# A change to a kernel

A Trainium2 kernel in Tile for eight cores. Each change is traced through the code before it is run; then its result is given, and at the end why.

## The inputs

From the reference program:

~~~python
kernel_name = 'mk_flamingo_gated_d1_seqx_r4_3bbf6c'
~~~

The reference program's inputs, by name, type and shape, before any split over the cores:

~~~text
x: bfloat16 [16, 256, 256]
ctx_1024: bfloat16 [16, 256, 256]
g_xattn: bfloat16 [1]
g_ffn: bfloat16 [1]
L0_xattn_Wq: bfloat16 [256, 256]
L0_xattn_bq: bfloat16 [256]
L0_xattn_Wk: bfloat16 [256, 256]
L0_xattn_bk: bfloat16 [256]
L0_xattn_Wv: bfloat16 [256, 256]
L0_xattn_bv: bfloat16 [256]
L0_xattn_Wo: bfloat16 [256, 256]
L0_xattn_bo: bfloat16 [256]
L0_ffn_w_router: bfloat16 [256, 8]
L0_ffn_w1: bfloat16 [8, 256, 512]
L0_ffn_w3: bfloat16 [8, 256, 512]
L0_ffn_w2: bfloat16 [8, 512, 256]
L0_ffn_ws1: bfloat16 [256, 512]
L0_ffn_ws3: bfloat16 [256, 512]
L0_ffn_ws2: bfloat16 [512, 256]
~~~

## The kernel

This version passes the check below.

~~~python
import math
from concourse import mybir
import concourse.bass as bass
from concourse.replica_groups import get_cc_xor_peer_info
dt = mybir.dt
AF = mybir.ActivationFunctionType
ALU = mybir.AluOpType
AX = mybir.AxisListType
BF, F32 = dt.bfloat16, dt.float32
WIDTH = ((128,) * 8, (128, 112, 96, 88, 80, 72, 64, 56))
START = [[sum(row[:i]) for i in range(9)] for row in WIDTH]
UNSAFE_SQ = (4.0 * 60.0) ** 2
NTANH = 2
WARM = {"w0": (6, 512)}
COLD = (0, 2, 3, 4, 5, 6, 7, 9, 12, 13, 14)
ENG = {'H00': 'a', 'H01': 'a', 'H02': 'a', 'H03': 'a', 'H04': 'v', 'H05': 'a', 'H06': 'v', 'H07': 'v', 'H10': 'a', 'H11': 'v', 'H12': 'v', 'H13': 'v', 'H14': 'v', 'H15': 'v', 'H16': 'a', 'H17': 'v', 'Wk': 'v', 'Wq': 'v', 'Wv': 'a', 'ct0': 'a', 'ct1': 'a', 'ga00': 'aa', 'ga01': 'aa', 'ga10': 'aa', 'ga11': 'aa', 'gt00': 'a', 'gt01': 'a', 'gt10': 'v', 'gt11': 'a', 'kp00': 'a', 'kp01': 'a', 'kp10': 'v', 'kp11': 'a', 'pc0': 'a', 'pc1': 'a', 'pc2': 'a', 'pc3': 'a', 'qp00h0': 'v', 'qp00h1': 'a', 'qp01h0': 'a', 'qp01h1': 'v', 'qp1h0': 'v', 'qp1h1': 'v', 'xt00': 'a', 'xt01': 'v', 'xt1': 'v'}
ORDER = """
w0 xl00 ct0 ct0 xl00 bias xl01 xl00 Wk Wv Wv Wq Wk xt00 xt00 bias Wq xl11 kp01 xl11 qp00h1 kp00 xl10 qp00h0 ct1 kp01
xl01 qp00h1 vp0 qp00h1 qp00h0 S3 xl01 S2 kp00 vp0 xt01 ct1 vp0 gates kp10 xt01 qp00h0 Wo S2 kp10 xl11 qp01h0 S1 gates
qp01h1 S3 Wo qp01h0 bounds PV2 qp01h1 S1 xl10 vp1 S0 xl10 qp01h0 S4 PV1 gates qp01h1 kp11 S0 xt1 kp11 PV3 PV0 bounds
xr00 vp1 vp1 xt1 S7 nm0 qp1h0 qp1h0 S4 qp1h1 S5 pa0 qp1h1 pa0 S6 bounds S7 PV4 xr10 pb0 S5 S6 bounds xr01 PV7 qp1h0 S9
qp1h1 PV5 pb0 PV6 S9 pb0 S10 bounds nm1 pa1 pa1 S11 S10 bounds pb1 S11 S8 bounds S8 pb0 PV9 pb1 pc0 S15 pb1 pc0 bounds
PV11 PV10 pb1 PV8 nm2 pc1 S12 S15 pc0 pc0 pc1 pc1 S14 S12 PV15 S14 pc1 rt0 pa2 rt0 pa2 S13 sg00 S13 rt0 PV12 sg00 gb00
gb00 gb00 PV13 PV14 gb01 gb00 sg01 gt00 fl0 gb01 sg01 xr11 pb2 gt00 gb01 ga00 sg00 ga00 rt0 gb01 ga00 sg01 pb2 pb2 gt01
ga01 ga01 nm3 pb2 ga01 G00 rt0 pc2 G00 pa3 G01 pa3 pc2 pc2 G00 pc2 gs0 gt01 pb3 gs0 G01 G04 H00 sh0 G04 pb3 pb3 G01 G04
pb3 H00 G05 pc3 G05 fl1 G05 pc3 G02 pc3 H01 C00 pc3 H01 rt1 G03 fl0 G02 H05 rt1 G02 sg10 rt1 G03 G03 sg10 so1 H05 sg10
so1 H02 G07 G07 H02 gb10 gb10 H03 H03 C01 G07 gb10 G06 C02 ft C03 gb11 gb11 G06 H04 G06 ft sg11 gb11 H06 H04 gb10 ga10
fl0 ft rt1 C04 C05 H06 fl1 sg11 H07 ft ga10 gt10 gb11 sg11 ft ga10 rt1 gt10 ga11 so1 G11 C06 ga11 ga11 G11 G10 G10 gs1
G11 G13 H07 gs1 ft H11 G14 G13 C07 G10 G12 H10 G13 FIN0 G14 G14 ft sh1 G12 H11 G12 H13 ft H12 H10 G16 G16 H14 G16 G15
H12 C10 G17 C11 G15 G17 gt11 H13 gt11 G15 H14 C12 H15 H15 G17 C13 H16 H16 C14 H17 fl1 C15 H17 C16 C17
"""
def input_shard_spec():
    ax = ("core_a", "core_b", "hbm")
    return {"x": (ax, None, None), "ctx_1024": (ax, None, None)}
def kernel(tc, ins, outs):
    nc = tc.nc
    x, ctx, out = ins["x"], ins["ctx_1024"], outs[0]
    w = {k[3:]: v for k, v in ins.items() if k.startswith("L0_")}
    with (
        tc.sbuf_pool(name="cst", bufs=1) as C,
        tc.sbuf_pool(name="wk", bufs=3) as W,
        tc.sbuf_pool(name="wr", bufs=1) as WR,
        tc.sbuf_pool(name="ws", bufs=5) as WS,
        tc.psum_pool(name="ps2", bufs=2) as P2,
        tc.psum_pool(name="ps3", bufs=3) as P3,
        tc.psum_pool(name="ps1", bufs=1) as P1,
    ):
        ones = C.tile([128, 128], BF, name="ones")
        nc.vector.memset(ones[:], 1.0)
        zrow = C.tile([128, 512], BF, name="zrow")
        nc.vector.memset(zrow[:], 0.0)
        ident = C.tile([128, 128], BF, name="ident")
        nc.gpsimd.affine_select(out=ident[:], in_=ones[:], compare_op=ALU.is_equal, fill=0.0, base=0,
                                pattern=[[-1, 128]], channel_multiplier=1)
        mhalf = C.tile([128, 2], F32, name="mhalf")
        nc.vector.memset(mhalf[:], -0.5)
        wn = {nm: C.tile([128, 2, 256], BF, name=nm + "_n") for nm in ("Wk", "Wq", "Wv", "Wo")}
        x_sb = C.tile([128, 2, 2, 256], BF, name="x_sb")
        c_sb = C.tile([128, 2, 2, 256], BF, name="c_sb")
        def ldw(eng, nm):
            eng.dma_start(out=wn[nm][:], in_=w["xattn_" + nm][:, :].rearrange("(t p) d -> p t d", p=128))
        def ldc(eng, b):
            eng.dma_start(out=c_sb[:, b], in_=ctx[b].rearrange("(t p) d -> p t d", p=128))
        def ldx(eng, g):
            eng.dma_start(out=x_sb[:, g], in_=x[:, g * 128:(g + 1) * 128, :].rearrange("b p d -> p b d"))
        bqr = C.tile([1, 256], BF, name="bqr")
        bvb = C.tile([128, 256], BF, name="bvb")
        bob = C.tile([128, 256], BF, name="bob")
        gx = C.tile([128, 2], BF, name="gx")
        wr = C.tile([128, 2, 8], BF, name="wr")
        ldx(nc.sync, 0)
        ldc(nc.scalar, 0)
        ldw(nc.sync, "Wk")
        ldw(nc.scalar, "Wq")
        warm = C.tile([128, 2], F32, name="warm")
        nc.scalar.activation(warm[:], mhalf[:], AF.Exp)
        nc.sync.dma_start(out=bqr[:], in_=w["xattn_bq"][None, :])
        ldw(nc.sync, "Wv")
        nc.sync.dma_start(out=bvb[:], in_=w["xattn_bv"][None, :].to_broadcast([128, 256]))
        ldc(nc.sync, 1)
        ldx(nc.sync, 1)
        nc.sync.dma_start(out=gx[:, 0:1], in_=ins["g_xattn"][None, :].to_broadcast([128, 1]))
        nc.sync.dma_start(out=gx[:, 1:2], in_=ins["g_ffn"][None, :].to_broadcast([128, 1]))
        ldw(nc.sync, "Wo")
        nc.sync.dma_start(out=bob[:], in_=w["xattn_bo"][None, :].to_broadcast([128, 256]))
        nc.sync.dma_start(out=wr[:], in_=w["ffn_w_router"][:, :].rearrange("(k p) e -> p k e", p=128))
        w1 = C.tile([128, 9, 2, 512], BF, name="w1")
        w3 = C.tile([128, 9, 2, 512], BF, name="w3")
        w2 = C.tile([128, 9, 4, 256], BF, name="w2")
        ws1, ws3, ws2 = w1[:, 8], w3[:, 8], w2[:, 8]
        nc.sync.dma_start(out=ws1, in_=w["ffn_ws1"][:, :].rearrange("(k p) h -> p k h", p=128))
        nc.sync.dma_start(out=ws3, in_=w["ffn_ws3"][:, :].rearrange("(k p) h -> p k h", p=128))
        nc.sync.dma_start(out=ws2, in_=w["ffn_ws2"][:, :].rearrange("(k p) d -> p k d", p=128))
        for e in range(8):
            nc.sync.dma_start(out=w1[:, e], in_=w["ffn_w1"][e].rearrange("(k p) h -> p k h", p=128))
            nc.sync.dma_start(out=w3[:, e], in_=w["ffn_w3"][e].rearrange("(k p) h -> p k h", p=128))
            nc.sync.dma_start(out=w2[:, e], in_=w["ffn_w2"][e].rearrange("(k p) d -> p k d", p=128))
        pm = P1.tile([128, 512], F32, name="pm", tag="o")
        def warm_pe(n, cols=512):
            for _ in range(n):
                nc.tensor.matmul(pm[:, 0:cols], ones[:], zrow[:, 0:cols], start=True, stop=True)
        V = C.tile([128, 2, 2, 16, 17], BF, name="V")
        nc.gpsimd.memset(V[:, :, :, :, 16:17], 1.0)
        hb = C.tile([128, 8], BF, name="hb")
        with nc.allow_low_precision("sums of zeros and a single one"):
            nc.vector.tensor_reduce(hb[:], ident[:].rearrange("p (j d) -> p j d", d=16), axis=AX.X, op=ALU.add)
        mcol = C.tile([128, 2], F32, name="mcol")
        nc.vector.tensor_reduce(mcol[:], hb[:].rearrange("p (i r) -> p r i", r=2), axis=AX.X, op=ALU.add)
        ltri = C.tile([128, 128], BF, name="ltri")
        nc.gpsimd.affine_select(out=ltri[:], in_=ones[:], compare_op=ALU.is_gt, fill=0.0, base=0,
                                pattern=[[1, 128]], channel_multiplier=-1)
        iota1 = C.tile([128, 128], BF, name="iota1")
        nc.gpsimd.iota(iota1[:], pattern=[[1, 128]], base=1, channel_multiplier=0, allow_small_or_imprecise_dtypes=True)
        bcol = C.tile([128, 2], F32, name="bcol")
        tg = C.tile([128, 2], F32, name="tg")
        rare = []
        def wk():
            return WR if rare else W
        def pmt(shape, dtype, name):
            if not rare:
                return P3.tile(shape, dtype, name=name, tag="m")
            flat = rare[0][:, 0:math.prod(shape[1:])]
            if len(shape) == 2:
                return flat
            return flat.rearrange("p (a b) -> p a b", a=shape[1])
        def tr(dst, src):
            if rare:
                nc.tensor.matmul(dst, src, ident[:], start=True, stop=True)
            else:
                nc.tensor.transpose(dst, src, ident[:])
        def copy(eng, dst, src):
            if eng == "a":
                nc.scalar.copy(dst, src)
            else:
                nc.vector.tensor_copy(dst, src)
        tbo = C.tile([128, 256], F32, name="tbo")
        tg3 = C.tile([128, 3], F32, name="tg3")
        wT = {nm: C.tile([128, 2, 256], BF, name=nm + "_T") for nm in wn}
        wkT, wqT, wvT, woT = (wT[nm] for nm in ("Wk", "Wq", "Wv", "Wo"))
        def warm(n, cols):
            warm_pe(n, cols)
            yield
        def wtrans(nm, eng):
            pt = pmt([128, 2, 2, 128], BF, name="pt")
            for k in range(2):
                for r in range(2):
                    tr(pt[:, k, r, :], wn[nm][:, r, k * 128:(k + 1) * 128])
            yield
            src = pt[:].rearrange("p k r f -> p k (r f)")
            if nm == "Wo":
                nc.vector.tensor_scalar(woT[:], src, tg[:, 0:1], None, ALU.mult)
            else:
                copy(eng, wT[nm][:], src)
            yield
        def ctrans(b, eng):
            pt = pmt([128, 2, 2, 128], BF, name="pt")
            for t in range(2):
                for k in range(2):
                    tr(pt[:, k, t, :], c_sb[:, b, t, k * 128:(k + 1) * 128])
            yield
            copy(eng, cT[:, b], pt[:].rearrange("p k r f -> p k (r f)"))
            yield
        def bias():
            for h in range(2):
                nc.tensor.matmul(pm[:, h:h + 1], bqr[:, h * 128:(h + 1) * 128], ones[0:1, 0:1], start=True, stop=True)
            yield
            nc.vector.tensor_copy(bcol[:], pm[:, 0:2])
            yield
        def gates():
            nc.scalar.activation(tg[:], gx[:], AF.Tanh)
            yield
            for i, s in enumerate((1.0 / 3.0, 1.0 / 6.0, 2.0 / 3.0)):
                nc.gpsimd.tensor_scalar(tg3[:, i:i + 1], tg[:, 1:2], s, None, ALU.mult)
            yield
            nc.gpsimd.tensor_scalar(tbo[:], bob[:], tg[:, 0:1], None, ALU.mult)
            yield
        def resid(g, b):
            nc.gpsimd.tensor_tensor(xb[:, g, b, :], tbo[:], x_sb[:, g, b, :], ALU.add)
            yield
        def layernorm(src, dst):
            st = wk().tile([128, 6], F32, name="st", tag="st")
            mv = wk().tile([128, 2], F32, name="mv", tag="mv", bufs=4)
            nc.vector.bn_stats(st[:], src)
            nc.vector.bn_aggr(mv[:], st[:])
            ve = wk().tile([128, 1], F32, name="ve", tag="ve")
            nc.vector.tensor_scalar(ve[:], mv[:, 1:2], 1e-5, None, ALU.add)
            yield
            rs = wk().tile([128, 1], F32, name="rs", tag="rs", bufs=4)
            nc.gpsimd.tensor_tensor(rs[:], ve[:], mhalf[:, 0:1], ALU.pow)
            yield
            nc.vector.tensor_scalar(dst, src, mv[:, 0:1], rs[:], ALU.subtract, ALU.mult)
            yield
        def xln(g, b):
            yield from layernorm(x_sb[:, g, b], xn[:, g, b])
        kT = C.tile([128, 2, 2, 256], BF, name="kT")
        qr = C.tile([128, 2, 2, 256], BF, name="qr")
        qT = C.tile([128, 2, 2, 2, 2, 128], BF, name="qT")
        xn = C.tile([128, 2, 2, 256], BF, name="xn")
        cT = C.tile([128, 2, 2, 256], BF, name="cT")
        xnT = C.tile([128, 2, 2, 256], BF, name="xnT")
        def kproj(b, h, eng):
            pp = pmt([128, 256], F32, name="pp")
            for k in range(2):
                nc.tensor.matmul(pp[:], wkT[:, k, h * 128:(h + 1) * 128], cT[:, b, k, :], start=k == 0, stop=k == 1)
            yield
            copy(eng, kT[:, b, h], pp[:])
            yield
        def vproj(b):
            pp = pmt([128, 2, 256], F32, name="pp")
            for t in range(2):
                for k in range(2):
                    nc.tensor.matmul(pp[:, t, :], cT[:, b, k, t * 128:(t + 1) * 128], wvT[:, k, :], start=k == 0, stop=k == 1)
            yield
            for t in range(2):
                nc.vector.tensor_tensor(V[:, b, t, :, 0:16], pp[:, t].rearrange("p (h d) -> p h d", d=16),
                                        bvb[:].rearrange("p (h d) -> p h d", d=16), ALU.add)
                yield
        def xtrans(g, bs, eng):
            n = len(bs)
            pt = pmt([128, 2, n * 128], BF, name="pt")
            for i, b in enumerate(bs):
                for k in range(2):
                    tr(pt[:, k, i * 128:(i + 1) * 128], xn[:, g, b, k * 128:(k + 1) * 128])
            yield
            copy(eng, xnT[:, g, :, bs[0] * 128:(bs[0] + n) * 128], pt[:])
            yield
        def qproj(g, bs, h, eng):
            n = len(bs) * 128
            cols = slice(bs[0] * 128, bs[0] * 128 + n)
            pp = pmt([128, n], F32, name="pp")
            for k in range(2):
                nc.tensor.matmul(pp[:], wqT[:, k, h * 128:(h + 1) * 128], xnT[:, g, k, cols], start=k == 0, stop=k == 1)
            yield
            if eng == "a":
                nc.scalar.activation(qr[:, g, h, cols], pp[:], AF.Identity, bias=bcol[:, h:h + 1])
            else:
                nc.vector.tensor_scalar(qr[:, g, h, cols], pp[:], bcol[:, h:h + 1], None, ALU.add)
            yield
            for par in range(2):
                nc.vector.tensor_scalar(qT[:, g, par, h].rearrange("p b t -> p (b t)")[:, cols], qr[:, g, h, cols],
                                        mcol[:, par:par + 1], None, ALU.mult)
            yield
        x2 = C.tile([128, 2, 2, 256], F32, name="x2")
        xb = C.tile([128, 2, 2, 256], F32, name="xb")
        xn2 = C.tile([128, 2, 2, 256], BF, name="xn2")
        xn2T = C.tile([128, 2, 2, 256], BF, name="xn2T")
        pos, pTs = {}, {}
        def S(j, keep_warm):
            g, b, h, ip = j // 8, (j // 4) % 2, (j // 2) % 2, 2 * (j % 2)
            ps = P2.tile([128, 2, 2, 2, 128], F32, name="ps", tag="s")
            if keep_warm:
                nc.tensor.matmul(ps[:, 0].rearrange("p a b c -> p (a b c)"), ones[:], zrow[:], start=True, stop=True)
            for kc in range(2):
                for i in range(2):
                    r = 32 * (ip + i)
                    nc.tensor.matmul(ps[:, i, kc], kT[r:r + 32, b, h, kc * 128:(kc + 1) * 128],
                                     qT[r:r + 32, g, :, h, b, :], start=True, stop=True)
            yield
            pT = wk().tile([128, 2, 2, 2, 128], BF, name="pT", tag="pT", bufs=4)
            nc.scalar.activation(pT[:], ps[:], AF.Exp, scale=0.25)
            pTs[j] = pT
            yield
        def PV(j):
            b, h, ip = (j // 4) % 2, (j // 2) % 2, 2 * (j % 2)
            if j // 4 not in pos:
                pos[j // 4] = P1.tile([128, 16, 17], F32, name="po", tag="o")
            po, pT = pos[j // 4], pTs[j]
            for i in range(2):
                for par in range(2):
                    hd = h * 8 + 2 * (ip + i) + par
                    for kc in range(2):
                        nc.tensor.matmul(po[:, hd, :], pT[:, i, kc, par, :], V[:, b, kc, hd, :], start=kc == 0, stop=kc == 1)
            yield
        ons, oTs = {}, {}
        def norm(u):
            po = pos[u]
            rec = wk().tile([128, 16], F32, name="rec", tag="rec")
            nc.vector.reciprocal(rec[:], po[:, :, 16])
            on = wk().tile([128, 256], BF, name="on", tag="on")
            nc.vector.tensor_tensor(on[:].rearrange("p (h d) -> p h d", d=16), po[:, :, 0:16],
                                    rec[:].unsqueeze(2).to_broadcast([128, 16, 16]), ALU.mult)
            ons[u] = on
            yield
        def post1a(u):
            g, b = u // 2, u % 2
            on = ons[u]
            pt = pmt([128, 256], BF, name="pt")
            for k in range(2):
                tr(pt[:, k * 128:(k + 1) * 128], on[:, k * 128:(k + 1) * 128])
            yield
            oT = wk().tile([128, 256], BF, name="oT", tag="oT")
            nc.vector.tensor_copy(oT[:], pt[:])
            oTs[u] = oT
            yield
        def post1b(u):
            g, b = u // 2, u % 2
            oT = oTs[u]
            pw = pmt([128, 256], F32, name="pw")
            for k in range(2):
                nc.tensor.matmul(pw[:], oT[:, k * 128:(k + 1) * 128], woT[:, k, :], start=k == 0, stop=k == 1)
            yield
            nc.vector.tensor_tensor(x2[:, g, b, :], pw[:], xb[:, g, b, :], ALU.add)
            yield from layernorm(x2[:, g, b, :], xn2[:, g, b, :])
        lgs = [C.tile([128, 2, 8], F32, name=f"lg{g}") for g in range(2)]
        def post2(u, eng):
            g, b = u // 2, u % 2
            pt2 = pmt([128, 2, 128], BF, name="pt2")
            for k in range(2):
                tr(pt2[:, k, :], xn2[:, g, b, k * 128:(k + 1) * 128])
            yield
            copy(eng, xn2T[:, g, :, b * 128:(b + 1) * 128], pt2[:])
            yield
            pl = pmt([128, 8], F32, name="pl")
            for k in range(2):
                nc.tensor.matmul(pl[:], xn2T[:, g, k, b * 128:(b + 1) * 128], wr[:, k, :], start=k == 0, stop=k == 1)
            yield
            nc.vector.tensor_copy(lgs[g][:, b, :], pl[:])
            yield
        M = C.tile([128, 2, 2, 8], BF, name="M")
        cwb = C.tile([128, 2, 2, 8], BF, name="cwb")
        rks = [C.tile([128, 2, 8], F32, name=f"rk{g}") for g in range(2)]
        cw2 = C.tile([128, 2, 9], F32, name="cw2")
        onr = C.tile([128, 2, 256], BF, name="onr")
        csort = C.tile([128, 2, 8], F32, name="csort")
        ctop = C.tile([128, 2, 8], F32, name="ctop")
        which = C.tile([128, 2, 8, 8], F32, name="which")
        eidx = C.tile([1, 2, 8], dt.int32, name="eidx")
        efl = C.tile([128, 2, 8], F32, name="efl")
        rss = C.tile([128, 2, 2, 8], F32, name="rss")
        cws = C.tile([128, 2, 2, 8], BF, name="cws")
        width = C.tile([128, 2, 8], F32, name="width")
        nc.gpsimd.memset(width[:, 0], WIDTH[0][0] + 0.75)
        for i in range(8):
            nc.gpsimd.memset(width[:, 1, i:i + 1], WIDTH[1][i] + 0.75)
        etab = C.tile([128, 9], F32, name="etab")
        turns = C.tile([1, 1], dt.int32, name="turns")
        code = C.tile([1, 2], dt.int32, name="code")
        codes = [None, None]
        frac = C.tile([128, 9], F32, name="frac")
        nc.gpsimd.iota(frac[:], pattern=[[1, 9]], base=0, channel_multiplier=0, allow_small_or_imprecise_dtypes=True)
        unsafe = C.tile([1, 1], F32, name="unsafe")
        def bounds():
            sqk = C.tile([128, 2, 2, 256], BF, name="sqk")
            sqq = C.tile([128, 2, 2, 256], BF, name="sqq")
            for b in range(2):
                nc.gpsimd.tensor_tensor(sqk[:, b], kT[:, b], kT[:, b], ALU.mult)
                yield
            for g in range(2):
                nc.gpsimd.tensor_tensor(sqq[:, g], qr[:, g], qr[:, g], ALU.mult)
                yield
            pb = pmt([128, 2, 8, 8], F32, name="pb")
            for i, sq in enumerate((sqk, sqq)):
                for j in range(8):
                    nc.tensor.matmul(pb[:, i, j, :], sq[:, j // 4, (j // 2) % 2, (j % 2) * 128:(j % 2 + 1) * 128], hb[:], start=True, stop=True)
            yield
            mk = wk().tile([128, 2], BF, name="mk", tag="mk")
            nc.vector.tensor_reduce(mk[:], pb[:].rearrange("p i j h -> p i (j h)"), axis=AX.X, op=ALU.max)
            yield
            pk = pmt([1, 2, 128], F32, name="pk")
            for i in range(2):
                nc.tensor.matmul(pk[:, i, :], mk[:, i:i + 1], ident[:], start=True, stop=True)
            yield
            kk = wk().tile([1, 2], F32, name="kk", tag="kk")
            nc.vector.tensor_reduce(kk[:], pk[:], axis=AX.X, op=ALU.max)
            nc.vector.tensor_scalar(unsafe[:], kk[:, 0:1], kk[:, 1:2], UNSAFE_SQ, ALU.mult, ALU.is_gt)
            nc.vector.tensor_scalar(unsafe[:], unsafe[:], 16.0, None, ALU.mult)
            yield
        def order(g):
            nc.vector.max(ctop[:, g], csort[:, g])
            nc.vector.tensor_tensor(which[:, g], csort[:, g].unsqueeze(1).to_broadcast([128, 8, 8]),
                                    ctop[:, g].unsqueeze(2).to_broadcast([128, 8, 8]), ALU.is_equal)
            by = which[:, g].unsqueeze(1).to_broadcast([128, 2, 8, 8])
            tmp = wk().tile([128, 2, 8, 8], F32, name="tmp", tag="tmp", bufs=1)
            nc.vector.tensor_tensor(tmp[:], rks[g][:].unsqueeze(2).to_broadcast([128, 2, 8, 8]), by, ALU.mult)
            nc.vector.tensor_reduce(rss[:, g], tmp[:], axis=AX.X, op=ALU.add)
            yield
            tmp = wk().tile([128, 2, 8, 8], F32, name="tmp", tag="tmp", bufs=1)
            nc.vector.tensor_tensor(tmp[:, 0], which[:, g], frac[:, 0:8].unsqueeze(1).to_broadcast([128, 8, 8]), ALU.mult)
            nc.vector.tensor_reduce(efl[:, g], tmp[:, 0], axis=AX.X, op=ALU.add)
            nc.vector.tensor_copy(eidx[:, g], efl[0:1, g])
            yield
            tmp = wk().tile([128, 2, 8, 8], F32, name="tmp", tag="tmp", bufs=1)
            nc.vector.tensor_tensor(tmp[:], cwb[:, g].unsqueeze(2).to_broadcast([128, 2, 8, 8]),
                                    which[:, g].unsqueeze(1).to_broadcast([128, 2, 8, 8]), ALU.mult)
            with nc.allow_low_precision("one nonzero term"):
                nc.vector.tensor_reduce(cws[:, g], tmp[:], axis=AX.X, op=ALU.add)
            yield
        every = [[C.tile([128, 8, 256], BF, name=f"every{g}{b}") for b in range(2)] for g in range(2)]
        def flags(g):
            for half in every[g]:
                nc.gpsimd.memset(half[:], 0.0)
            yield
            cf = wk().tile([1, 8], F32, name="cf", tag="cf")
            nc.vector.tensor_tensor(cf[:], (ctop if g else csort)[0:1, g], width[0:1, g], ALU.is_gt)
            if g:
                nc.vector.scalar_tensor_tensor(cf[:], frac[0:1, 0:8], 1.0, cf[:], ALU.add, ALU.mult)
            cs = wk().tile([1, 1], F32, name="cs", tag="cs")
            nc.vector.tensor_reduce(cs[:], cf[:], axis=AX.X, op=ALU.max if g else ALU.add)
            nc.vector.tensor_tensor(cs[:], cs[:], unsafe[:], ALU.add)
            nc.vector.tensor_copy(code[:, g:g + 1], cs[:])
            yield
            codes[g] = nc.values_load(code[0:1, g:g + 1], min_val=0, max_val=24)
            yield
        def run(gen):
            for _ in gen:
                pass
        def overflow(g):
            if g == 0:
                run(order(0))
            nc.vector.tensor_copy(etab[:, 0:8], efl[:, g])
            tmp = wk().tile([128, 2, 8], F32, name="tmp", tag="tmp", bufs=1)
            nc.vector.tensor_tensor(tmp[:], rss[:, g], width[:, g].unsqueeze(1).to_broadcast([128, 2, 8]), ALU.is_gt)
            nc.vector.tensor_tensor(tmp[:], tmp[:], cws[:, g], ALU.mult)
            nc.vector.tensor_scalar(cw2[:, :, 0:8], tmp[:], tg3[:, 2:3], None, ALU.mult)
            nc.vector.tensor_copy(turns[:], code[:, g:g + 1])
        def redo(g, big):
            kf = kT[:].rearrange("p b h t -> p (b h t)")
            vf, of = V[:].rearrange("p b k h d -> p (b k h d)"), onr[:].rearrange("p b d -> p (b d)")
            qf, hbf = qr[:, g].rearrange("p h t -> p (h t)"), wk().tile([128, 8], F32, name="hbf", tag="ex")
            nc.vector.tensor_copy(hbf[:], hb[:])
            with tc.For_i(0, 2) as b:
                ps, pt = rare[0][:, 0:256], rare[0][:, 256:512].rearrange("p (k f) -> p k f", k=2)
                with tc.For_i(0, 2) as h:
                    po = big[:, 0, 0:17]
                    kh = wk().tile([128, 256], BF, name="kh", tag="kh", bufs=1)
                    qh = wk().tile([128, 128], BF, name="qh", tag="qh", bufs=1)
                    vh = wk().tile([128, 2, 136], BF, name="vh", tag="vh", bufs=1)
                    oh = wk().tile([128, 128], F32, name="oh", tag="oh", bufs=1)
                    nc.vector.tensor_copy(kh[:], kf[:, bass.ds(h * 256 + b * 512, 256)])
                    nc.vector.tensor_copy(qh[:], qf[:, bass.ds(h * 256 + b * 128, 128)])
                    for k in range(2):
                        nc.vector.tensor_copy(vh[:, k], vf[:, bass.ds(h * 136 + b * 544 + k * 272, 136)])
                    with tc.For_i(0, 8) as j:
                        q1 = wk().tile([128, 128], BF, name="q1", tag="q1", bufs=1)
                        nc.vector.tensor_scalar(q1[:], qh[:], hbf[:, bass.ds(j, 1)], None, ALU.mult)
                        nc.tensor.matmul(ps, q1[:], kh[:], start=True, stop=True)
                        mx = wk().tile([128, 1], F32, name="mx", tag="mx")
                        nc.vector.tensor_reduce(mx[:], ps, axis=AX.X, op=ALU.max)
                        nc.vector.tensor_scalar(mx[:], mx[:], -0.25, None, ALU.mult)
                        pe = wk().tile([128, 256], BF, name="pe", tag="on")
                        nc.scalar.activation(pe[:], ps, AF.Exp, bias=mx[:], scale=0.25)
                        for k in range(2):
                            tr(pt[:, k], pe[:, k * 128:(k + 1) * 128])
                        pT = wk().tile([128, 2, 128], BF, name="pTr", tag="oT")
                        nc.vector.tensor_copy(pT[:], pt)
                        v1 = wk().tile([128, 2, 17], BF, name="v1", tag="v1", bufs=1)
                        nc.vector.tensor_copy(v1[:], vh[:, :, bass.ds(j * 17, 17)])
                        for k in range(2):
                            nc.tensor.matmul(po, pT[:, k], v1[:, k], start=k == 0, stop=k == 1)
                        rec = wk().tile([128, 1], F32, name="rec", tag="rec")
                        nc.vector.reciprocal(rec[:], po[:, 16:17])
                        nc.vector.tensor_scalar(oh[:, bass.ds(j * 16, 16)], po[:, 0:16], rec[:], None, ALU.mult)
                    nc.vector.tensor_copy(of[:, bass.ds(h * 128 + b * 256, 128)], oh[:])
            for b in range(2):
                u = 2 * g + b
                ons[u] = onr[:, b]
                run(post1a(u))
                run(post1b(u))
                run(post2(u, "v"))
            run(route(g))
            nc.vector.tensor_scalar(cw2[:, :, 0:8], cwb[:, g], tg3[:, 2:3], None, ALU.mult)
            nc.vector.tensor_copy(cw2[:, :, 8:9], tg3[:, 0:1].unsqueeze(1).to_broadcast([128, 2, 1]))
            nc.vector.tensor_copy(etab[:], frac[:])
            nc.vector.memset(turns[:], 9)
            nc.vector.memset(accs[g][:], 0.0)
        def dense(g, i, big):
            w1f, w3f = (wt[:].rearrange("p e k h -> p (e k h)") for wt in (w1, w3))
            w2f, cwf = w2[:].rearrange("p e c d -> p (e c d)"), cw2[:].rearrange("p t e -> p (t e)")
            py2 = rare[0][:].rearrange("p (t f) -> p t f", t=2)
            eint = wk().tile([1, 1], dt.int32, name="eint", tag="eint")
            nc.vector.tensor_copy(eint[:], etab[0:1, bass.ds(i, 1)])
            e = nc.tensor.value_load(eint[0:1, 0:1], min_val=0, max_val=8)
            hs = wk().tile([128, 4, 256], BF, name="hs", tag="hs", bufs=2)
            for cp in range(2):
                p = big[:].rearrange("p w (c f) -> p w c f", c=2)
                for wi, wf in enumerate((w1f, w3f)):
                    for ci in range(2):
                        c = cp * 2 + ci
                        for k in range(2):
                            nc.tensor.matmul(p[:, wi, ci, :], wf[:, bass.ds(e * 1024 + (k * 512 + c * 128), 128)], xn2T[:, g, k, :],
                                             start=k == 0, stop=k == 1)
                run(act_mul(hs[:, cp * 2:cp * 2 + 2, :], p[:, 0], p[:, 1], [128, 2, 256], False, None))
            for t in range(2):
                py = py2[:, t]
                for c in range(4):
                    nc.tensor.matmul(py, hs[:, c, t * 128:(t + 1) * 128], w2f[:, bass.ds(e * 1024 + c * 256, 256)], start=c == 0, stop=c == 3)
                nc.vector.scalar_tensor_tensor(x2[:, g, t, :], py, cwf[:, bass.ds(i + t * 9, 1)], x2[:, g, t, :], ALU.mult, ALU.add)
        def route(g):
            lg, rk = lgs[g], rks[g]
            m8 = wk().tile([128, 2, 8], F32, name="m8", tag="m8")
            for b in range(2):
                nc.vector.max(m8[:, b, :], lg[:, b, :])
            nc.vector.tensor_tensor(M[:, g], lg[:], m8[:, :, 1:2].to_broadcast([128, 2, 8]), ALU.is_ge)
            df = wk().tile([128, 2, 8], F32, name="df", tag="df")
            nc.vector.tensor_tensor(df[:], lg[:], m8[:, :, 0:1].to_broadcast([128, 2, 8]), ALU.subtract)
            yield
            pr = pmt([128, 3, 8], F32, name="pr")
            nc.tensor.matmul(pr[:, 0, :], ltri[:], M[:, g, 0, :], start=True, stop=True)
            nc.tensor.matmul(pr[:, 1, :], ltri[:], M[:, g, 1, :], start=True, stop=False)
            nc.tensor.matmul(pr[:, 1, :], ones[:], M[:, g, 0, :], start=False, stop=True)
            for b in range(2):
                nc.tensor.matmul(pr[:, 2, :], ones[:], M[:, g, b, :], start=b == 0, stop=b == 1)
            yield
            nc.vector.scalar_tensor_tensor(rk[:], pr[:, 0:2], 1.0, M[:, g], ALU.add, ALU.mult)
            nc.vector.scalar_tensor_tensor(csort[:, g], frac[:, 0:8], 1.0 / 16.0, pr[:, 2], ALU.mult, ALU.add)
            yield
            ex = wk().tile([128, 2, 8], F32, name="ex", tag="ex")
            nc.scalar.activation(ex[:], df[:], AF.Exp)
            yield
            sm = wk().tile([128, 2], F32, name="sm", tag="sm")
            nc.vector.tensor_reduce(sm[:], ex[:], axis=AX.X, op=ALU.add)
            rc = wk().tile([128, 2], F32, name="rc", tag="rc")
            nc.vector.reciprocal(rc[:], sm[:])
            nc.vector.tensor_tensor(ex[:], ex[:], M[:, g], ALU.mult)
            nc.vector.tensor_tensor(cwb[:, g], ex[:], rc[:].unsqueeze(2).to_broadcast([128, 2, 8]), ALU.mult)
            yield
        def act_mul(h_out, p1, p3, shape, tanh_form, scal):
            full, n = [128, shape[1], 512 // shape[1]], shape[2]
            sl = wk().tile(full, BF, name="sl", tag="sl")[:, :, 0:n]
            if tanh_form:
                nc.scalar.activation(sl, p1, AF.Tanh, scale=0.5)
                yield
                u = wk().tile(full, BF, name="u", tag="u")[:, :, 0:n]
                nc.vector.scalar_tensor_tensor(u, sl, 1.0, p1, ALU.add, ALU.mult)
                sl = u
            else:
                nc.scalar.activation(sl, p1, AF.Silu)
                yield
            if scal is None:
                nc.vector.tensor_tensor(h_out, p3, sl, ALU.mult)
            else:
                nc.vector.scalar_tensor_tensor(h_out, p3, scal, sl, ALU.mult, ALU.mult)
            yield
        accs, hss = {}, {}
        def SG1(g, cp, tanh_form):
            if g not in hss:
                hss[g] = wk().tile([128, 4, 256], BF, name="hs", tag="hs", bufs=2)
            hs = hss[g]
            p = P2.tile([128, 2, 2, 256], F32, name="p", tag="s")
            for wi, wt in enumerate((ws1, ws3)):
                for ci in range(2):
                    c = cp * 2 + ci
                    for k in range(2):
                        nc.tensor.matmul(p[:, wi, ci, :], wt[:, k, c * 128:(c + 1) * 128], xn2T[:, g, k, :],
                                         start=k == 0, stop=k == 1)
            yield
            yield from act_mul(hs[:, cp * 2:cp * 2 + 2, :], p[:, 0], p[:, 1], [128, 2, 256], tanh_form, tg3[:, 1:2] if tanh_form else tg3[:, 0:1])
        def SG2(g, acc=None):
            if acc is None:
                acc = (P1 if g else P3).tile([128, 2, 256], F32, name="acc", tag="mo"[g])
                accs[g] = acc
            hs = hss[g]
            for t in range(2):
                for c in range(4):
                    nc.tensor.matmul(acc[:, t, :], hs[:, c, t * 128:(t + 1) * 128], ws2[:, c, :], start=t + c == 0, stop=False,
                                     skip_group_check=True)
            yield
        Gs = [C.tile([128, 2, START[g][7] + 128], BF, name=f"G{g}") for g in range(2)]
        nc.gpsimd.memset(Gs[1][:, :, START[1][8]:], 0.0)
        own = {}
        def fetch():
            for i in range(8):
                e = nc.sync.value_load(eidx[0:1, 1, i:i + 1], min_val=0, max_val=7)
                wx = own[i] = WS.tile([128, 2, 2, 512], BF, name="wx", tag="wx")
                for j, nm in enumerate(("w1", "w3")):
                    nc.sync.dma_start(out=wx[:, j], in_=w["ffn_" + nm][bass.ds(e, 1)].rearrange("o (k p) h -> p (o k) h", p=128))
                yield
        def ranks(g):
            return rss[:, 1] if g else rks[0]
        def weights(g):
            return cws[:, 1] if g else cwb[:, 0]
        GTs = [C.tile([128, 8, 2, 128], BF, name=f"GT{g}") for g in range(2)]
        xgs = [C.tile([128, 2, START[g][8]], BF, name=f"xg{g}") for g in range(2)]
        csls = [C.tile([128, 8], F32, name=f"csl{g}") for g in range(2)]
        def Gbuild(g, hf):
            for e in range(4 * hf, 4 * hf + 4):
                for t in range(2):
                    nc.vector.tensor_scalar(Gs[g][:, t, START[g][e]:START[g][e + 1]], iota1[:, 0:WIDTH[g][e]], ranks(g)[:, t, e:e + 1], None, ALU.is_equal)
                yield
        def gather(g, hf, eng):
            px = P2.tile([128, 2, 512], F32, name="px", tag="s")
            lo, hi = START[g][4 * hf], START[g][4 * hf + 4]
            for k in range(2):
                for t in range(2):
                    nc.tensor.matmul(px[:, k, 0:hi - lo], xn2[:, g, t, k * 128:(k + 1) * 128], Gs[g][:, t, lo:hi], start=t == 0, stop=t == 1)
            yield
            for k in range(2):
                copy(eng[k], xgs[g][:, k, lo:hi], px[:, k, 0:hi - lo])
                yield
        def gslot(g, ntanh):
            pc = pmt([128, 8], F32, name="pc")
            for e in range(8):
                for t in range(2):
                    nc.tensor.matmul(pc[:, e:e + 1], Gs[g][:, t, START[g][e]:START[g][e] + 128], weights(g)[:, t, e:e + 1], start=t == 0, stop=t == 1)
            yield
            if ntanh:
                nc.vector.tensor_scalar(csls[g][:, 0:ntanh], pc[:, 0:ntanh], tg3[:, 0:1], None, ALU.mult)
            nc.vector.tensor_scalar(csls[g][:, ntanh:8], pc[:, ntanh:8], tg3[:, 2:3], None, ALU.mult)
            yield
        def gtrans(g, hf, eng):
            pg = pmt([128, 4, 2, 128], BF, name="pg")
            for e in range(4):
                for t in range(2):
                    tr(pg[:, e, t, :], Gs[g][:, t, START[g][4 * hf + e]:START[g][4 * hf + e] + 128])
            yield
            copy(eng, GTs[g][:, 4 * hf:4 * hf + 4], pg[:])
            yield
        hts, yss = {}, {}
        def G1(g, i, tanh_form):
            n, lo = WIDTH[g][i], START[g][i]
            p = P2.tile([128, 2, 4, 128], F32, name="p", tag="s")
            for wi, wt in enumerate((own[i][:, 0], own[i][:, 1]) if g else (w1[:, i], w3[:, i])):
                for c in range(4):
                    for k in range(2):
                        nc.tensor.matmul(p[:, wi, c, 0:n], wt[:, k, c * 128:(c + 1) * 128],
                                         xgs[g][:, k, lo:lo + n], start=k == 0, stop=k == 1)
            yield
            h = wk().tile([128, 4, 128], BF, name="h", tag="h")[:, :, 0:n]
            hts[g, i] = h
            yield from act_mul(h, p[:, 0, :, 0:n], p[:, 1, :, 0:n], [128, 4, n], tanh_form, None)
        def G2(g, i, eng):
            h, n, e = hts[g, i], WIDTH[g][i], i
            w2f = w2[:].rearrange("p e c d -> p (e c d)")
            if g:
                e = nc.tensor.value_load(eidx[0:1, 1, i:i + 1], min_val=0, max_val=7)
            py = pmt([128, 256], F32, name="py")
            for c in range(4):
                nc.tensor.matmul(py[0:n], h[:, c, :], w2f[:, bass.ds(e * 1024 + c * 256, 256)], start=c == 0, stop=c == 3)
            yield
            ys = wk().tile([128, 256], BF, name="ys", tag="ys")
            if eng == "a":
                nc.scalar.mul(ys[0:n], py[0:n], csls[g][0:n, i:i + 1])
            else:
                nc.vector.tensor_scalar(ys[0:n], py[0:n], csls[g][0:n, i:i + 1], None, ALU.mult)
            yss[g, i] = ys
            yield
        def SC(g, i):
            n = WIDTH[g][i]
            for t in range(2):
                nc.tensor.matmul(accs[g][:, t, :], GTs[g][0:n, i, t, :], yss[g, i][0:n], start=False, stop=i == 7 and t == 1, skip_group_check=True)
            yield
        mine = C.tile([128, 2, 2, 256], BF, name="mine")
        def finish(g):
            def total():
                for b in range(2):
                    nc.vector.tensor_tensor(mine[:, g, b], accs[g][:, b], x2[:, g, b], ALU.add)
            total()
            with tc.If(codes[g] > 0):
                rare.append(P3.tile([128, 512], F32, name="rare", tag="m"))
                big = P2.tile([128, 2, 512], F32, name="big", tag="s")
                with tc.If(codes[g] > 15) as c:
                    redo(g, big)
                with c.Else():
                    overflow(g)
                n = nc.values_load(turns[0:1, 0:1], min_val=1, max_val=9)
                with tc.For_i(0, n) as i:
                    dense(g, i, big)
                nc.scalar.activation(wk().tile([128, 2], F32, name="last", tag="last")[:], mhalf[:], AF.Silu)
                total()
            rare.clear()
        def pieces_of(g, cc):
            return [(b, slice(64 * h, 64 * h + 64), cc.sems[4 * g + 2 * b + h]) for b in range(2) for h in range(2)]
        def send(g, cc):
            pieces = pieces_of(g, cc)
            for arm in tc.SwitchCoreId([mybir.EngineType.Pool], n=128):
                r = arm.logical % 8
                to = get_cc_xor_peer_info(arm.logical, r)
                for b, rows, sem in pieces:
                    cc.remote_dma(every[g][b][rows, r, :], mine[rows, g, b], remote_sem=sem, pid=to.peer_pid,
                                  routing_id=to.peer_routing_id, dma_engine_mask=to.peer_dma_mask)
                if r == 0:
                    inc = sum(get_cc_xor_peer_info(arm.logical + q, q).peer_dma_mask.bit_count() for q in range(8))
                    for b, rows, sem in pieces:
                        cc.wait_inc(sem, inc, acquire=[every[g][b][rows]])
        def store(g, cc):
            for b, rows, sem in pieces_of(g, cc):
                dst = out[:, g * 128:(g + 1) * 128, :].rearrange("(r b) p d -> b p r d", b=2)[b]
                nc.sync.dma_start(out=dst[rows], in_=every[g][b][rows])
        NT = NTANH
        steps = {}
        def add(name, gen, *args):
            steps[name] = gen(*args)
        E = ENG
        for n, (k, c) in WARM.items():
            add(n, warm, k, c)
        for nm in wn:
            add(nm, wtrans, nm, E.get(nm, "v"))
        add("bias", bias)
        add("gates", gates)
        add("bounds", bounds)
        for b in range(2):
            add(f"ct{b}", ctrans, b, E.get(f"ct{b}", "v"))
            add(f"vp{b}", vproj, b)
            for h in range(2):
                add(f"kp{b}{h}", kproj, b, h, E.get(f"kp{b}{h}", "v"))
        for g in range(2):
            for b in range(2):
                add(f"xr{g}{b}", resid, g, b)
                add(f"xl{g}{b}", xln, g, b)
        for nm, g, bs in (("00", 0, (0,)), ("01", 0, (1,)), ("1", 1, (0, 1))):
            add("xt" + nm, xtrans, g, bs, E.get("xt" + nm, "v"))
            for h in range(2):
                add(f"qp{nm}h{h}", qproj, g, bs, h, E.get(f"qp{nm}h{h}", "v"))
        for j in range(16):
            add(f"S{j}", S, j, j not in COLD)
            add(f"PV{j}", PV, j)
        for u in range(4):
            add(f"nm{u}", norm, u)
            add(f"pa{u}", post1a, u)
            add(f"pb{u}", post1b, u)
            add(f"pc{u}", post2, u, E.get(f"pc{u}", "v"))
        for g in range(2):
            nt = NT if g == 0 else 0
            add(f"rt{g}", route, g)
            if g:
                add("so1", order, 1)
                add("ft", fetch)
            add(f"fl{g}", flags, g)
            for hf in range(2):
                add(f"sg{g}{hf}", SG1, g, hf, g == 0)
                add(f"gb{g}{hf}", Gbuild, g, hf)
                add(f"ga{g}{hf}", gather, g, hf, E.get(f"ga{g}{hf}", "av"))
                add(f"gt{g}{hf}", gtrans, g, hf, E.get(f"gt{g}{hf}", "v"))
            add(f"sh{g}", SG2, g)
            add(f"gs{g}", gslot, g, nt)
            for e in range(8):
                add(f"G{g}{e}", G1, g, e, e < nt)
                add(f"H{g}{e}", G2, g, e, E.get(f"H{g}{e}", "a"))
                add(f"C{g}{e}", SC, g, e)
        first, last = ORDER.split("FIN0")
        def part(g, names):
            with tc.manual_schedule():
                for name in names.split():
                    next(steps[name])
            finish(g)
        part(0, first)
        with tc.collective(replica_groups=[list(range(8))], shared_outs=[h[:] for pair in every for h in pair], sems=8) as cc:
            send(0, cc)
            part(1, last)
            store(0, cc)
            send(1, cc)
            store(1, cc)
~~~

## The check

Each version is built for the chip and then run in the instruction-level simulator with its race detector on. The run must end, and the outputs must be finite and agree with the reference within bounds. A version can fail by a data race, a semaphore race, a deadlock, NaN or inf, wrong values, a read of memory that it has not written, or a refusal by the build. The simulator fills memory that was never written with NaN and refuses most reads of bytes that still belong to an earlier tile. Tile gives a tile its slot at its first write; tiles of one tag take their slots in the order in which the code first writes them, while other ready work may be reordered; a deadlock over slots is found when the kernel is built. The race detector takes semaphore waits and drains, with what follows from them, as order. Queue order serves between TensorE's matmuls and transposes, except in the row-tile case below; on another engine it does not order a compute instruction's write after an earlier compute instruction's read, whatever the distance. It also counts as data races, when nothing orders them, two engines on one PSUM bank and 32-partition quadrant, reads included; two matmuls from different row tiles of one tiling mode into one bank and quadrant; and two Pool instructions in which different Q7 cores both read or both write the same 16 partitions, the cores being counted from each operand's start partition. A wait on an engine's compute instruction covers its earlier compute instructions. Most reads of SBUF or PSUM bytes last written under another tensor's name are refused, padding included.

## Change 1, to the kernel above

~~~diff
--- before.py
+++ after.py
@@ -25,8 +25,8 @@
 ga01 ga01 nm3 pb2 ga01 G00 rt0 pc2 G00 pa3 G01 pa3 pc2 pc2 G00 pc2 gs0 gt01 pb3 gs0 G01 G04 H00 sh0 G04 pb3 pb3 G01 G04
 pb3 H00 G05 pc3 G05 fl1 G05 pc3 G02 pc3 H01 C00 pc3 H01 rt1 G03 fl0 G02 H05 rt1 G02 sg10 rt1 G03 G03 sg10 so1 H05 sg10
 so1 H02 G07 G07 H02 gb10 gb10 H03 H03 C01 G07 gb10 G06 C02 ft C03 gb11 gb11 G06 H04 G06 ft sg11 gb11 H06 H04 gb10 ga10
-fl0 ft rt1 C04 C05 H06 fl1 sg11 H07 ft ga10 gt10 gb11 sg11 ft ga10 rt1 gt10 ga11 so1 G11 C06 ga11 ga11 G11 G10 G10 gs1
-G11 G13 H07 gs1 ft H11 G14 G13 C07 G10 G12 H10 G13 FIN0 G14 G14 ft sh1 G12 H11 G12 H13 ft H12 H10 G16 G16 H14 G16 G15
+ft rt1 C04 C05 H06 fl1 sg11 H07 ft ga10 gt10 gb11 sg11 ft ga10 rt1 gt10 ga11 so1 G11 C06 ga11 ga11 G11 G10 fl0 G10 gs1
+G11 G13 H07 gs1 ft H11 G14 G13 C07 G10 G12 H10 G13 G14 G14 ft sh1 G12 H11 G12 H13 ft H12 FIN0 H10 G16 G16 H14 G16 G15
 H12 C10 G17 C11 G15 G17 gt11 H13 gt11 G15 H14 C12 H15 H15 G17 C13 H16 H16 C14 H17 fl1 C15 H17 C16 C17
 """
 def input_shard_spec():
~~~

### Trace

1. Hunk, first line pair: the third `fl0` entry moves from before `ft rt1 C04` to between `G11 G10` and `G10 gs1`. It touches `code[0:1, 0:1]` and the registers in `codes[0]`. Second line pair: `FIN0` moves from after `H10 G13` to after `ft H12`, so `G14 G14 ft sh1 G12 H11 G12 H13 ft H12` join part 0. It touches the tags "s" (P2, 2 slots), "m" (P3, 3 slots), "o" (P1), "wx" (5 slots), and the place of `finish(0)`.

2. `fl0`, third step: `codes[g] = nc.values_load(code[0:1, g:g + 1], ...)`. Its producer, `nc.vector.tensor_copy(code[:, g:g + 1], cs[:])`, is the second step, still earlier. `fl1` writes column 1 only, and `finish(0)` still follows the load. Nothing breaks here.

3. `ft` and `sh1`: each `ft` turn loads `eidx[0:1, 1, i:i + 1]`, written by the second turn of `so1` long before. A sixth wx tile waits for G11's matmuls, already listed. `sh1` takes the single "o" slot, last held by `po` of u=3, whose reader `nm3` is earlier. `finish(0)` touches no "o" tile. Both close.

4. Tag "s" at the new `FIN0`. G1 takes three turns: matmuls, Silu, product. G14 has turns 1, 2, 3 and G12 has turns 1, 2, 3 before `FIN0`. So both slots come free and `big` gets one. In the passing order G14 and G12 each had only turn 1, so the block depended on G14's later turns; those need no new "s" or "m" tile, so work listed after `FIN0` could supply the release ahead of the block.

5. Tag "m" at the new `FIN0`. `acc` for g=0 comes from P3 with tag `"mo"[g]`, so "m": one slot, held until the second `total()` inside the If. Two slots remain. First writes run H11 (py), H10 (py), H13 (py), H12 (py), then `rare`. H11 turn 2 frees a slot for H13. H12 needs H10's slot, and H10 turn 2 is the first entry after `FIN0`; on ScalarE (`'H10': 'a'`) it reads only `py` and `csls`, so it can supply that release.

6. After that the three slots hold acc, H13 and H12. `rare` is first written inside the If, by `redo` or `dense`. Who frees a slot for it? Not acc, since `nc.vector.memset(accs[g][:], 0.0)` and `total()` sit inside the same If. That leaves H12 turn 2 or H13 turn 2, both with engine 'v'.

7. Where are those turns? Part 1 lists `H10 G16 G16 H14 G16 G15 H12 C10 G17 C11 G15 G17 gt11 H13`. On VectorE, G16 turn 3 (the product in `act_mul`) stands before H12 turn 2, inside `tc.manual_schedule()`. It needs G16 turn 1, whose `p` is an "s" tile coming after `big` in code order. Tiles of one tag are first written in that order, so G16 follows `big`, which is written inside the If.

8. Chain: If needs a slot for `rare`; the slot needs H12 turn 2; in the listed VectorE order that follows G16 turn 3; that needs G16's `p`; that waits for `big`; `big` is in the If. H13 turn 2 stands later still. The cycle closes provided the manual order is kept on VectorE.

9. Does the same chain exist in the passing order? There acc, H11 and H10 hold "m" at `FIN0`. H11 turn 2 is on VectorE behind only G14 turn 3, and G14's `p` was already written. Neither H11 nor G14 needs a tile behind `rare` or `big`. H13 and H12 then come after `rare`. So that order has an exit which the new one loses.

10. Could H12 turn 2 be taken out of order? Its data are ready, and other ready work may be reordered outside a manual block. The name and use of `manual_schedule` indicate that the listed order is the engine order; the printed lines do not show more.

11. Weighing: the moved `fl0`, `ft` and `sh1` close. The "m" shortage does not depend on run-time flags, since slots are given at the build whether or not the If is taken. The forecast is a slot deadlock found at the build; the remaining doubt is whether H12's evacuation may overtake G16's product.

Verdict before the run: it deadlocks (chance of passing: 14 in 100).

### Result

The version deadlocked.

~~~text
concourse.bass_interp.DeadlockException: Deadlock detected!
Tile rare_1620 (needed by I-1619, BassTileConditionalBlock from kernel.py::648) is waiting for a slot of tag 'm' of pool 'ps3' (bufs=3); all of that tag's slots are held by acc_996, py_1585, py_1611.
If the tiles on a line above must be live at the same time, raise bufs= for their tag or give some of them another tag.
Core 0, ins I-1854, BassTileSwitchBlock from kernel.py::665 deadlocked waiting for instruction I-1850, InstTensorTensor from kernel.py::646 to complete in instruction I-1854
Core 0, ins I-1854, BassTileSwitchBlock from kernel.py::665 deadlocked waiting for instruction I-1849, InstTensorTensor from kernel.py::646 to complete in instruction I-1854
Core 0, ins I-2436, InstMatmult from kernel.py::615 deadlocked waiting for instruction I-1683, InstMatmult from kernel.py::449 to start in instruction I-2436
Core 0, ins I-2437, InstMatmult from kernel.py::615 deadlocked waiting for instruction I-2436, InstMatmult from kernel.py::615 to start in instruction I-2437
Core 0, ins I-2437, InstMatmult from kernel.py::615 deadlocked waiting for instruction I-1683, InstMatmult from kernel.py::449 to start in instruction I-2437
Core 0, ins I-2438, InstMatmult from kernel.py::615 deadlocked waiting for instruction I-2437, InstMatmult from kernel.py::615 to start in instruction I-2438
Core 0, ins I-2439, InstMatmult from kernel.py::615 deadlocked waiting for instruction I-2437, I
~~~

## Trying a fix

Steps 5 to 8 found this: `rare_1620`, needed by the If I-1619, waits on tag "m", held by acc_996, py_1585 and py_1611, by listing order likely the accumulator, H13 and H12. A repair must list H12's evacuation, preceded by H10's, before `FIN0`.

~~~diff
--- before.py
+++ after.py
@@ -27,6 +27,6 @@
 so1 H02 G07 G07 H02 gb10 gb10 H03 H03 C01 G07 gb10 G06 C02 ft C03 gb11 gb11 G06 H04 G06 ft sg11 gb11 H06 H04 gb10 ga10
 ft rt1 C04 C05 H06 fl1 sg11 H07 ft ga10 gt10 gb11 sg11 ft ga10 rt1 gt10 ga11 so1 G11 C06 ga11 ga11 G11 G10 fl0 G10 gs1
-G11 G13 H07 gs1 ft H11 G14 G13 C07 G10 G12 H10 G13 G14 G14 ft sh1 G12 H11 G12 H13 ft H12 FIN0 H10 G16 G16 H14 G16 G15
-H12 C10 G17 C11 G15 G17 gt11 H13 gt11 G15 H14 C12 H15 H15 G17 C13 H16 H16 C14 H17 fl1 C15 H17 C16 C17
+G11 G13 H07 gs1 ft H11 G14 G13 C07 G10 G12 H10 G13 G14 G14 ft sh1 G12 H11 G12 H13 ft H12 H10 H12 FIN0 G16 G16 H14 G16 G15
+ C10 G17 C11 G15 G17 gt11 H13 gt11 G15 H14 C12 H15 H15 G17 C13 H16 H16 C14 H17 fl1 C15 H17 C16 C17
 """
 def input_shard_spec():
~~~

With H12's second turn in part 0, `rare` takes its slot while acc and H13 keep the other two. Tag "ys" then holds H11, H10 and H12, exactly its three slots; C07 precedes them, C10 still precedes H13's second turn, and the If allocates from `WR`. Both "s" slots are released by the third turns of G14 and G12. The remaining risk is another cycle or race that the deadlock hid around the moved block. Chance of passing: 87 in 100.

The patched version passed the check.

The run confirms that the listed order now builds and passes; it was not run on a chip. It does not confirm which holders py_1585 and py_1611 are. The patch cures the fault and keeps both moves, giving up only the freedom of two evacuations to follow the block. "must list H12's evacuation, preceded by H10's" is too strong: an earlier `FIN0` also serves, as the passing kernel shows, and no run tested H10's part alone.

## Why change 1 failed

The check's text gives the rule: tiles of one tag are first written in code order, and a deadlock over slots is found at the build. A tile first written inside an If, when all of that tag's slots are held, therefore needs a release that does not itself wait for that If. Before the change, H11's evacuation was such a release at `FIN0`, since nothing ahead of it on VectorE needed a tile that follows one of the block's in its tag. After the change, `acc` has its last accesses inside the If, so its release waits for that If, and the evacuations of H12 and H13 are listed behind G16's product, whose `p` follows `big` in tag "s".

On a chip. The build stops while the instructions are being ordered, so no program exists and nothing reaches a chip.

The trace in hindsight. Steps 5 to 8 decided it and hold. Step 9's comparison recounts correctly too.

Steps 8 and 10 rested on a reading of `manual_schedule`, whose code is not printed. The results support it: the evacuation of H12 did not overtake while it was listed after `FIN0`, and the patched version passed with it listed before. Which `py` tiles the message names remains an inference from the ids and the listing. The passing run shows no second fault behind the first, so the moved `fl0`, `ft` and `sh1` are harmless for the check, as steps 2 and 3 found.

To carry over. When a block that first writes a tile inside an If is moved in a hand-ordered list, count that tag's slots at the new place. Then follow each holder's release along its engine's list, to see whether it passes through a step that needs something from the block, or a tile that follows one of the block's in its tag.
